# A change to a kernel

A Trainium2 kernel in raw Bass. Each change is traced through the code before it is run; then its result is given, and at the end why.

## The inputs

The reference program's inputs, by name, type and shape:

~~~text
L0_attn_x: float32 [8, 512, 512]
L0_attn_qkv_w: float32 [1536, 512]
L0_attn_qkv_norm_w: float32 [512]
L0_attn_proj_w: float32 [512, 512]
L0_attn_proj_norm_w: float32 [512]
L0_attn_norm_w: float32 [512]
L0_attn_s: float32 [16]
L0_ffn_W1: float32 [2048, 512]
L0_ffn_W2: float32 [512, 2048]
L0_ffn_W3: float32 [2048, 512]
~~~

## The kernel

This version passes the check below. Parts that the changes do not touch are left out, as marked.

~~~python
from contextlib import ExitStack
import numpy as np
import concourse.bass as bass
from concourse import mybir
ALU = mybir.AluOpType
ACT = mybir.ActivationFunctionType
AX = mybir.AxisListType
F32 = mybir.dt.float32
F16 = mybir.dt.float16
I32 = mybir.dt.int32
P = 128
EXPONENT = 0x7F800000
LN_EPS = 1e-5
RMS_EPS = float(np.finfo(np.float32).eps)
OUT_NORM_EPS = 1e-6
TINY = 1e-30
X_SCALE = 2.0 ** 11
W_SCALE = 2.0 ** 15
QKV_SCALE = 2.0 ** 6
SCORE_SCALE = 2.0 ** -20
def macaron_kernel(nc, x, qkv_w, qkv_norm_w, proj_w, proj_norm_w, norm_w, s, w1, w2, w3, out):
    B, T, D = x.shape
    H = w1.shape[0]
    HEADS = s.shape[0]
    HD = D // HEADS
    TT = T // P
    KT = D // P
    HT = H // P
    HG = P // HD
    GROUPS = HEADS // HG
    QKV_T = 3 * D // P
    PROJ_T = D // P
    QK_SCALE = float(HD) ** -0.5
    STAGES = 4
    FOURTHS = 4
    BUTTERFLIES = HT.bit_length() - 1
    assert (D, T, HG, QKV_T, PROJ_T, HT) == (512, 512, 4, 12, 4, 16)
    HID_SCALE = W_SCALE / D
    ctx = ExitStack()
    with ctx:
        def sb(name, shape, dt=F32):
            return ctx.enter_context(nc.sbuf_tensor(name, shape, dt))
        def sem(name):
            return ctx.enter_context(nc.semaphore(name))
# ... lines 45 to 54 left out
        qT = sb("qT", [P, T])
# ... lines 56 to 59 left out
        work = sb("work", [P, max(sum(sizes.values()), early_use)])
# ... lines 61 to 68 left out
        gate, hfull, qdec, flow = at["gate"], at["hfull"], at["qdec"], at["flow"]
        BLOCKS = 3
        qs = at["qs"].bitcast(F16).rearrange("p (h t) -> p h t", h=HG)
        ks = at["ks"].bitcast(F16).rearrange("p (h t) -> p h t", h=HG)
        kdec = at["kdec"].bitcast(F16).rearrange("p (a e) -> p a e", a=2)
        sc = at["sc"].bitcast(F16).rearrange("p (b a h t) -> p b a h t", b=2, a=2, h=HG)
        q_parts = sc[:, 0].rearrange("p a h t -> p a (h t)")
        k_parts = sc[:, 1].rearrange("p a h t -> p a (h t)")
        def values(buffer):
            return buffer.rearrange("p t d -> p (t d)").bitcast(F16).rearrange("p (t g a e) -> p t g a e", t=TT, g=GROUPS, a=2)
        state = at["state"].rearrange("p (c e) -> p c e", c=TT - 1)
# ... lines 80 to 128 left out
        def bank(name):
            return ctx.enter_context(nc.psum_tensor(name, [P, 512], F32))
# ... lines 131 to 145 left out
        q_hi, q_lo, q_dec = sem("q_hi"), sem("q_lo"), sem("q_dec")
        q_moved, k_moved = sem("q_moved"), sem("k_moved")
        k_hi, k_lo, kd_hi, kd_lo = sem("k_hi"), sem("k_lo"), sem("kd_hi"), sem("kd_lo")
# ... lines 149 to 165 left out
        def feed_forward(which, slots):
            steps = []
            for j in range(HT):
                steps += [("gate", j)] + slots.get(3 * j, []) + [("lin", j)] + slots.get(3 * j + 1, [])
                if j:
                    steps += [("down", j - 1)]
                steps += [("low", j)] + slots.get(3 * j + 2, [])
            return steps + [("down", HT - 1)] + slots.get(3 * HT, []) + [("resid", (which, t)) for t in range(TT)]
        def norm_steps(which):
            pre = [("stat", which)] + [("prep", (which, t)) for t in range(3)]
            tr0 = [("turn", (which, 0)), ("prep", (which, 3)), ("turn", (which, 1))]
            tr1 = [("turn", (which, 2)), ("turn", (which, 3))]
            return pre, tr0, tr1
        def add(slots, at, steps):
            slots.setdefault(at, []).extend(steps)
        def attention_slots(at):
            slots = {}
            pre, tr0, tr1 = norm_steps("qkv")
            add(slots, at, tr0)
            add(slots, at + 1, tr1)
            for t in range(TT):
                add(slots, at + 3 + t // 2, [("v", t)])
            at += 7
            for g in range(GROUPS):
                b = at + (3 + TT) * g
                add(slots, b - 3, [("q", g)])
                add(slots, b - 2, [("qlow", g), ("k", g)])
                add(slots, b - 1, [("klow", g), ("kturn", g)])
                add(slots, b, [("score", (g, 0)), ("kv", g)])
                add(slots, b + 1, [("score", (g, 1)), ("state", g)])
                for c in range(TT):
                    add(slots, b + 2 + c, [("pv", (g, c))] + ([("score", (g, c + 2))] if c < TT - 2 else []))
            at += (3 + TT) * (GROUPS - 1) + 1 + TT
            pre, tr0, tr1 = norm_steps("o")
            add(slots, at + 1, [("ostat", 0), ("ostat", 1)])
            add(slots, at + 3, [("ostat", 2), ("ostat", 3)])
            add(slots, at + 5, pre)
            add(slots, at + 7, tr0)
            add(slots, at + 8, tr1)
            add(slots, at + 9, [("proj", 0), ("proj", 1)])
            add(slots, at + 10, [("proj", 2), ("proj", 3)])
            pre, tr0, tr1 = norm_steps("ffn2")
            add(slots, at + 11, pre)
            add(slots, at + 13, tr0)
            add(slots, at + 14, tr1)
            assert at + 14 <= 3 * HT
            return slots
        def second_slots():
            slots = {}
            pre, tr0, tr1 = norm_steps("ffn1")
            add(slots, 10, pre)
            add(slots, 14, tr0)
            add(slots, 15, tr1)
            add(slots, 40, norm_steps("qkv")[0])
            return slots
        def last_attention_slots():
            slots = attention_slots(1)
            return {**slots, 0: norm_steps("qkv")[0]}
        def first_steps():
            pre, tr0, tr1 = norm_steps("ffn1")
            steps = [("wsum", 0), ("wsum", 1), pre[0], ("wscale", 0)] + pre[1:] + tr0
            steps += tr1 + [("wprep", 0), ("wprep", 1)]
            steps += [("wturn", 0), ("wprep", 2), ("wturn", 1), ("wprep", 3), ("wsum", 2), ("wsum", 3), ("wscale", 1)]
            flies = [(t, st) for t in range(KT) for st in range(BUTTERFLIES)]
            n_pre, n_tr0, n_tr1 = norm_steps("next")
            for j in range(HT):
                steps += [("gate", j)]
# ... lines 233 to 239 left out
                if j < HT - 1:
                    steps += [("wturn", 2 * j + 3)]
                if j < HT - 2:
                    steps += [("wprep", 2 * j + 5)]
                if j < HT - 4 and j % 2:
                    steps += [("wscale", (j + 3) // 2)]
                if 0 < j <= 2 * KT:
                    steps += [("w2sum", j - 1)]
                steps += [("fly", f) for f in flies[2 * j:2 * j + 2]]
                if j >= 3 and j % 3 == 0 and j <= 3 * FOURTHS:
                    steps += [("qsum", j // 3 - 1)]
                if j == HT - 3:
                    steps += [("wtop", 0), ("qmean", 0)]
                steps += [("low", j)]
            for j in range(HT + 1):
                if j < HT:
                    steps += [("w2turn", j)]
                if j:
                    steps += [("w2had", j - 1)]
            slots = {0: n_pre, 2: n_tr0, 3: n_tr1, 4: [("decay", 0)], 5: [("qscale", 0)], 6: [("qprep", 0), ("qscale", 1)]}
            for r in range(8):
                slots[7 + r] = [("qturn", r)]
                if r < 6:
                    slots[7 + r] = [("qscale", r + 2)] + slots[7 + r]
                if r < 7:
                    slots[7 + r] += [("qprep", r + 1)]
            for j in range(HT):
                steps += [("down", j)] + slots.get(j, [])
            return steps + [("resid", ("ffn1", t)) for t in range(TT)]
        FIRST = first_steps()
        WITH_ATTENTION = feed_forward("ffn1", attention_slots(0))
        SECOND = feed_forward("ffn2", second_slots())
        SECOND_WITH_ATTENTION = feed_forward("ffn2", last_attention_slots())
        LAST = feed_forward("ffn2", {})
        NORM = norm_steps("qkv")[0]
        def bank_use(step, arg):
            if step == "turn":
                return arg[1] % 2, 2
            if step == "v":
# ... lines 279 to 288 left out
        def count_uses(steps):
            fills, copies, uses, before = [0, 0], [0, 0], {}, {}
            for step, arg in steps:
                before[step, arg] = tuple(copies)
                use = bank_use(step, arg)
                if use:
                    uses[step, arg] = (use[0], fills[use[0]])
                    fills[use[0]] += 1
                    copies[use[0]] += use[1]
                elif step == "pv":
                    uses[step, arg] = uses["pv", (arg[0], 0)]
            return uses, before, tuple(fills), tuple(copies)
        USES = {id(x): count_uses(x) for x in (FIRST, WITH_ATTENTION, SECOND, SECOND_WITH_ATTENTION, LAST, NORM)}
        class Place:
            def __init__(self, steps, fills, copies, ffn=0, attn=0, norm=None, stats=None, block=0, loaded=0, x2=x2, y=yt, x=None):
                self.steps, self.ffn, self.attn, self.norm, self.stats = steps, ffn, attn, norm or {}, stats or {}
                self.uses, self.before, self.all_fills, self.all_copies = USES[id(steps)]
                self.fills, self.copies, self.x2, self.y = fills, copies, x2, y
                self.x, self.block, self.loaded = x, block, loaded
                self.which = "ffn1" if steps is FIRST or steps is WITH_ATTENTION else "ffn2"
            def filled(self, step, arg):
                b, n = self.uses[step, arg]
                return b, self.fills[b] + (n + 1)
            def copied(self, step, arg, b):
                return self.copies[b] + self.before[step, arg][b]
            def after(self):
                return ([a + n for a, n in zip(self.fills, self.all_fills)],
                        [a + n for a, n in zip(self.copies, self.all_copies)])
        def known_zero(v):
            return isinstance(v, int) and v <= 0
# ... lines 319 to 327 left out
            def first_of(i):
                before = i - 1
                m, m_ln = before * 4 + 2, before * 3 + 2
                a = Place(WITH_ATTENTION, [fills[b] + before * per_fill[b] for b in range(2)],
                          [copies[b] + before * per_copy[b] for b in range(2)], ffn=2 * i - 1, attn=before,
                          norm={"qkv": m, "o": m + 1, "ffn2": m + 2}, stats={"qkv": m_ln, "ffn2": m_ln + 1},
                          block=i, loaded=i)
                run(a)
                return a.after(), m + 2, m_ln + 1
# ... lines 337 to 346 left out
        def attention_buffers(place):
            return place.x or (place.x2, place.y)
        def norm_source(place, which):
            return {"ffn1": xin, "next": x_next, "qkv": x1}.get(which) or attention_buffers(place)[0]
        def norm_target(place, which):
            return xt if which in ("ffn1", "next") else attention_buffers(place)[1]
        def hidden(place, j):
            return first_hid[j] if place.steps is FIRST else hid[:, j % 2]
        block = ctx.enter_context(nc.Block())
        @block.sync
        def _(sp):
            def load_chunk(j):
                for m, mat in enumerate((w1, w3)):
                    sp.dma_start(stage[:, j % STAGES, m, :], mat[P * j:P * (j + 1), :]).then_inc(w_loaded[j % STAGES], 16)
            def load_quarter(q, dst, done):
                src = qkv_w[q * D:(q + 1) * D, :] if q < 3 else proj_w
                sp.dma_start(dst, src.rearrange("(c p) d -> p c d", p=P)).then_inc(done, 16)
            def load_w2(t):
                sp.dma_start(w2n[:, t, :], w2[P * t:P * (t + 1), :]).then_inc(w2_loaded[t], 16)
# ... lines 366 to 369 left out
            for j in range(STAGES, HT):
# ... lines 371 to 376 left out
                if j == 10:
                    sp.dma_start(x_next, x[1].rearrange("(t p) d -> p t d", p=P)).then_inc(x_next_loaded, 16)
                    for dst, src in ((qnw_row, qkv_norm_w), (nw_row, norm_w), (pw_row, proj_norm_w), (s_row, s)):
                        sp.dma_start(dst[:], src.rearrange("(a n) -> a n", a=1).partition_broadcast(P)).then_inc(rows_loaded, 16)
                if j >= 9 and j % 3 == 0:
                    q = j // 3 - 2
# ... lines 383 to 408 left out
            def link(ins):
                chain[0] += 1
                ins.then_inc(pool_chain, 1)
                pool.wait_ge(pool_chain, chain[0])
# ... lines 413 to 466 left out
                        nc.gpsimd.iota(tiny[:, 0:1], [[0, 1]], base=P, channel_multiplier=-1,
                                       allow_small_or_imprecise_dtypes=True).then_inc(decay_numbers, 1)
                        pool.wait_ge(decay_exp, 1)
                        nc.gpsimd.affine_select(out=mask[:], in_=mask[:], pattern=[[0, HEADS], [1, P]], compare_op=ALU.is_ge,
                                                fill=0.0, base=0, channel_multiplier=-1).then_inc(decay_exp, 1)
            program(pool, run)
        @block.scalar
        def _(act):
            act.wait_ge(pool_const, 1)
            nc.scalar.copy(ident16[:], ident[:]).then_inc(act_const, 1)
            act.wait_ge(dve_const, 1)
            squares = [(act_const, 1)]
            def sum_squares(v, out, done):
                act.wait_ge(*squares[-1])
                nc.scalar.activation(junk[:], v, ACT.Square, accum_out=out).then_inc(done, 1)
                squares.append((done, 1 + sum(1 for d, _ in squares if d is done)))
            def run(place):
                n = place.ffn
                for step, arg in place.steps:
                    if step == "wsum":
                        j = arg
                        act.wait_ge(w_loaded[j % STAGES], 32 * (j // STAGES + 1))
                        for m in range(2):
                            sum_squares(stage[:, j % STAGES, m, :], row_ss[:, j, m:m + 1], w_ss)
                    elif step == "w2sum":
# ... lines 492 to 501 left out
                    elif step == "w2turn":
# ... lines 503 to 507 left out
                        else:
                            act.wait_ge((hfull_ready, lo_ready)[j], HT)
                        nc.scalar.copy(w2c[j % 2], a_bank[b][:]).then_inc(a_free[b], 1)
                    elif step == "w2had":
                        j = arg
# ... lines 513 to 526 left out
                    elif step == "qscale":
                        act.wait_ge(q_scales, 1)
                        for r in (2 * arg, 2 * arg + 1):
                            act.wait_ge(wst_loaded[r // 4], 16)
                            part = 6 if r < QKV_T else 7
                            nc.scalar.activation(wst[:, r, :], wst[:, r, :], ACT.Copy, scale=tiny[:, part:part + 1]).then_inc(q_scaled, 1)
                    elif step == "gate":
                        j = arg
# ... lines 535 to 540 left out
                    elif step == "lin":
# ... lines 542 to 547 left out
                        elif j != 1 and not known_zero(n * (HT - 1) + max(j - 1, 0)):
                            act.wait_ge(d_step, n * (HT - 1) + max(j - 1, 0))
                        nc.scalar.copy(hidden(place, j)[:, 0, :], hfull).then_inc(hi_ready, 1)
                    elif step == "turn":
                        which, t = arg
# ... lines 553 to 555 left out
                                       a_bank[b][:].rearrange("p (k t) -> p k t", k=KT)).then_inc(a_free[b], 1)
                    elif step == "qturn":
                        b, fill = place.filled(step, arg)
                        act.wait_ge(a_ready[b], fill)
                        dst, r = (wqkv, 2 * arg) if 2 * arg < QKV_T else (wproj, 2 * arg - QKV_T)
                        nc.scalar.copy(dst[:, :, P * r:P * (r + 2)].rearrange("p k (a t) -> p a k t", a=2),
                                       a_bank16[b]).then_inc(a_free[b], 1)
                    elif step == "q":
                        b, fill = place.filled(step, arg)
                        act.wait_ge(a_ready[b], fill)
                        ag = place.attn * GROUPS + arg
                        if not known_zero(ag):
                            act.wait_ge(q_lo, ag)
                            act.wait_ge(q_dec, ag)
                        nc.scalar.mul(qT[:], a_bank[b][:], QKV_SCALE / X_SCALE).then_inc(a_free[b], 1)
                        act.wait_ge(a_free[b], place.copied(step, arg, b) + 1)
                        nc.scalar.copy(q_parts[:, 0, :], qT[:]).then_inc(q_hi, 1)
                    elif step == "k":
                        b, fill = place.filled(step, arg)
                        ag = place.attn * GROUPS + arg
                        act.wait_ge(a_ready[b], fill)
                        if not known_zero(ag):
                            act.wait_ge(sc_lo, TT * ag)
                        nc.scalar.mul(flow, a_bank[b][:], QKV_SCALE / X_SCALE).then_inc(a_free[b], 1)
                        act.wait_ge(a_free[b], place.copied(step, arg, b) + 1)
                        nc.scalar.copy(k_parts[:, 0, :], flow).then_inc(k_hi, 1)
                    elif step == "v":
                        t = arg
                        b, fill = place.filled(step, arg)
                        act.wait_ge(a_ready[b], fill)
                        if t == 0 and not known_zero(place.attn) and place.x is None:
                            act.wait_ge(y_stored, 16 * place.attn)
                        nc.scalar.mul(values(attention_buffers(place)[0])[:, t, :, 0, :],
                                      a_bank[b][:].rearrange("p (g e) -> p g e", g=GROUPS), QKV_SCALE / X_SCALE).then_inc(a_free[b], 1)
                    elif step == "kturn":
                        b, _ = place.filled(step, arg)
                        act.wait_ge(a_free[b], place.copied(step, arg, b) + 1)
                        nc.scalar.copy(kdec[:, 0, :], flow[:, 0:(TT - 1) * P]).then_inc(kd_hi, 1)
                    elif step == "score":
                        g, c = arg
                        b, _ = place.filled(step, arg)
                        act.wait_ge(a_free[b], place.copied(step, arg, b) + 1)
                        nc.scalar.copy(sc[:, c % 2, 0], flow.rearrange("p (h t) -> p h t", h=HG)).then_inc(sc_hi, 1)
                    elif step == "pv" and arg[1] == TT - 1:
                        g = arg[0]
# ... lines 601 to 606 left out
        @block.vector
        def _(dve):
            chain = [0]
            def link(ins):
                chain[0] += 1
                ins.then_inc(dve_chain, 1)
                dve.wait_ge(dve_chain, chain[0])
            def power(out, in_, flip):
                if flip:
                    return nc.vector.tensor_scalar(out.bitcast(I32), in_.bitcast(I32), EXPONENT, EXPONENT,
                                                   ALU.bitwise_and, ALU.bitwise_xor)
                return nc.vector.tensor_scalar(out.bitcast(I32), in_.bitcast(I32), EXPONENT, None, ALU.bitwise_and)
            def move(parts, dst, blocks, part):
                for i in blocks:
                    for h in range(HG):
                        ins = nc.vector.tensor_copy(dst[HD * i:HD * (i + 1), h, :], parts[HD * h:HD * (h + 1), part, :])
                return ins
            def inverse_norm(out, ss):
                link(nc.vector.tensor_scalar(out.bitcast(I32), ss.bitcast(I32), 24, None, ALU.logical_shift_right))
                return nc.vector.tensor_scalar(out.bitcast(I32), out.bitcast(I32), -float(1 << 23), float(189 << 23),
                                               ALU.mult, ALU.add)
            dve.wait_ge(pool_const, 4)
            ip, ij = junk[:, 2 * P:3 * P].bitcast(I32), junk[:, 3 * P:4 * P].bitcast(I32)
            link(nc.vector.tensor_tensor(ip, ip, ij, ALU.bitwise_and))
            for shift in (4, 2, 1):
                link(nc.vector.tensor_scalar(ij, ip, shift, None, ALU.logical_shift_right))
                link(nc.vector.tensor_tensor(ip, ip, ij, ALU.bitwise_xor))
            link(nc.vector.tensor_scalar(ip, ip, 1, None, ALU.bitwise_and))
# ... lines 635 to 640 left out
            def run(place):
                n, a = place.ffn, place.attn
                for step, arg in place.steps:
# ... lines 644 to 658 left out
                    elif step == "wturn":
                        j, m = divmod(arg, 2)
                        b, fill = place.filled(step, arg)
                        dst = (w1t, w3t)[m][:, :, :, P * j:P * (j + 1)]
                        dve.wait_ge(a_ready[b], fill)
                        dve.wait_ge(a_free[b], place.copied(step, arg, b) + 1)
                        nc.vector.tensor_tensor(dst[:, 1], a_bank[b][:].rearrange("p (k h) -> p k h", k=KT), dst[:, 0],
                                                ALU.subtract).then_inc(a_free[b], 1)
                    elif step == "wtop":
                        dve.wait_ge(w_sc, HT // 2)
                        link(nc.vector.tensor_tensor(f2[:], rows[:, 1, :, 0], rows[:, 1, :, 1], ALU.mult))
                        nc.vector.tensor_reduce(tops[:, 0:1], f2[:], AX.X, ALU.max)
                        dve.wait_ge(w2_ss, 4 * KT)
                        link(nc.vector.tensor_reduce(tiny[:, 11:11 + KT], ss2[:], AX.X, ALU.add))
                        nc.vector.tensor_reduce(tops[:, 1:2], tiny[:, 11:11 + KT], AX.X, ALU.max).then_inc(w2_tops, 1)
                        dve.wait_ge(w2_all, 1)
                        link(inverse_norm(tiny[:, 5:6], top_all[:, 1:2]))
                        link(power(tiny[:, 4:5], top_all[:, 0:1], True))
                        link(nc.vector.tensor_tensor(tiny[:, 5:6], tiny[:, 5:6], tiny[:, 4:5], ALU.mult))
                        link(nc.vector.tensor_scalar(tiny[:, 5:6], tiny[:, 5:6], 2.0 * HID_SCALE / 2.0 ** 6 * W_SCALE, None, ALU.mult))
                        nc.vector.tensor_scalar(f2[:], f2[:], tiny[:, 5:6], 0.25 / HID_SCALE, ALU.mult, ALU.mult).then_inc(w2_f, 1)
                        link(nc.vector.reciprocal(ffn_unscale[:], tiny[:, 5:6]))
                        link(nc.vector.tensor_scalar(ffn_unscale[:], ffn_unscale[:], 0.5 / float(np.sqrt(H)), None, ALU.mult))
                    elif step == "w2had":
                        j = arg
                        dve.wait_ge(w2_hi, j + 1)
                        nc.vector.scalar_tensor_tensor(out=w2t[:, 1, j, :], in0=had_bank[j % 2][:], scalar=f2[:, j:j + 1],
                                                       in1=w2t[:, 0, j, :], op0=ALU.mult, op1=ALU.subtract).then_inc(w2_lo, 1)
                    elif step == "decay":
# ... lines 688 to 694 left out
                        nc.vector.tensor_reduce(decay_bound[:], s_row[:], AX.X, ALU.max).then_inc(decay_fit, 1)
                        dve.wait_ge(decay_fit, 1)
                        nc.vector.tensor_scalar(decay_bound[:], decay_bound[:], 0.0, None, ALU.max)
                        dve.wait_ge(decay_numbers, 3)
                        nc.vector.tensor_scalar(junk[:, 0:P], junk[:, 0:P], 0.0, None, ALU.max).then_inc(decay_rates, 1)
                        for i, row in ((1, qnw_row), (2, pw_row)):
                            link(nc.vector.tensor_reduce(tiny[:, i:i + 1], row[:], AX.X, ALU.max, apply_absolute_value=True))
                            link(nc.vector.tensor_scalar(tiny[:, i:i + 1], tiny[:, i:i + 1], TINY, None, ALU.max))
                            link(power(tiny[:, i:i + 1], tiny[:, i:i + 1], True))
                            link(nc.vector.tensor_scalar(tiny[:, i:i + 1], tiny[:, i:i + 1], 0.25, None, ALU.mult))
                            link(nc.vector.tensor_scalar(row[:], row[:], tiny[:, i:i + 1], None, ALU.mult))
                            link(nc.vector.reciprocal(tiny[:, 8 + i:9 + i], tiny[:, i:i + 1]))
                        dve.wait_ge(decay_top, 1)
                        link(power(decay_bound[:], decay_bound[:], True))
                        link(nc.vector.tensor_scalar(decay_bound[:], decay_bound[:], 0.25, None, ALU.mult))
                        dve.wait_ge(act_const, 2)
                        nc.vector.tensor_scalar(lam_rev[:], lam_rev[:], decay_bound[:], None, ALU.mult)
                        dve.wait_ge(decay_exp, 2)
                        nc.vector.tensor_scalar(mask[:], mask[:], decay_bound[:], None, ALU.mult).then_inc(decay_fit, 1)
                        dve.wait_ge(q_scales, 1)
                        nc.vector.tensor_scalar(proj_scale[:], tiny[:, 4:5], tiny[:, 10:11], 1.0 / X_SCALE, ALU.mult, ALU.mult)
                        link(nc.vector.tensor_scalar(tiny[:, 8:9], tiny[:, 3:4], tiny[:, 9:10], None, ALU.mult))
                        link(nc.vector.reciprocal(o_scale[:], decay_bound[:]))
                        link(nc.vector.tensor_scalar(o_scale[:], o_scale[:], QK_SCALE / (QKV_SCALE ** 3 * SCORE_SCALE), None, ALU.mult))
                        link(nc.vector.tensor_scalar(o_scale[:], o_scale[:], tiny[:, 8:9], tiny[:, 8:9], ALU.mult, ALU.mult))
# ... lines 720 to 738 left out
                    elif step == "low":
                        j = arg
                        dve.wait_ge(hi_ready, n * HT + (j + 1))
                        parts = hidden(place, j)
                        nc.vector.tensor_tensor(parts[:, 1, :], hfull, parts[:, 0, :], ALU.subtract).then_inc(lo_ready, 1)
                    elif step == "resid":
                        which, t = arg
# ... lines 746 to 749 left out
                        nc.vector.scalar_tensor_tensor(out=dst[:, t, :], in0=d_bank[t][:], scalar=ffn_unscale[:],
                                                       in1=src[:, t, :], op0=ALU.mult, op1=ALU.add).then_inc(res_done, 1)
                    elif step == "stat" and arg != "o":
                        m, m_ln = place.norm[arg], place.stats[arg]
# ... lines 754 to 763 left out
                        for t in range(TT):
                            nc.vector.bn_stats(stat[:, t, :], src[:, t, :]).then_inc(ln_stats, 1)
                        dve.wait_ge(ln_stats, TT * (m_ln + 1))
                        even, odd = stat[:, 0:TT, 1], stat[:, 0:TT, 4]
# ... lines 768 to 783 left out
                    elif step == "ostat":
                        t = arg
                        src = attention_buffers(place)[0]
                        dve.wait_ge(a_free[1], place.copied(step, arg, 1))
                        nc.vector.bn_stats(stat[:, t, :], src[:, t, :]).then_inc(o_stats, 1)
                        nc.vector.tensor_tensor(src[:, t, :], src[:, t, :], nw_row[:], ALU.mult).then_inc(o_scaled, 1)
                        dve.wait_ge(o_scaled, TT * a + (t + 1))
                        nc.vector.bn_stats(stat[:, TT + t, :], src[:, t, :]).then_inc(o_stats, 1)
                    elif step == "stat":
                        m = place.norm[arg]
# ... lines 794 to 839 left out
                    elif step == "qsum":
                        dve.wait_ge(qst_loaded, 16 * (arg + 1))
                        nc.vector.tensor_reduce(asum[:, 4 * arg:4 * arg + 4], qst, AX.X, ALU.add,
                                                apply_absolute_value=True).then_inc(q_sum, 1)
                    elif step == "qmean":
                        dve.wait_ge(q_all, 1)
                        nc.vector.tensor_reduce(tiny[:, 3:4], asum_all[:, 0:QKV_T], AX.X, ALU.add)
                        link(nc.vector.tensor_reduce(tiny[:, 4:5], asum_all[:, QKV_T:QKV_T + PROJ_T], AX.X, ALU.add))
                        nc.vector.tensor_scalar(tiny[:, 3:4], tiny[:, 3:4], 1.0 / (3 * D * D), 1e-5, ALU.mult, ALU.max)
                        link(nc.vector.tensor_scalar(tiny[:, 4:5], tiny[:, 4:5], 1.0 / (D * D), 1e-5, ALU.mult, ALU.max))
                        nc.vector.reciprocal(tiny[:, 6:8], tiny[:, 3:5]).then_inc(q_scales, 1)
                    elif step == "qlow":
                        ag = a * GROUPS + arg
                        dve.wait_ge(q_hi, ag + 1)
                        nc.vector.tensor_tensor(q_parts[:, 1, :], qT[:], q_parts[:, 0, :], ALU.subtract).then_inc(q_lo, 1)
                        move(q_parts, qs, (0, 2), 0)
                        dve.wait_ge(q_lo, ag + 1)
                        move(q_parts, qs, (1,), 1).then_inc(q_moved, 1)
                    elif step == "klow":
                        ag = a * GROUPS + arg
                        dve.wait_ge(k_hi, ag + 1)
                        nc.vector.tensor_tensor(k_parts[:, 1, :], flow, k_parts[:, 0, :], ALU.subtract).then_inc(k_lo, 1)
                        move(k_parts, ks, (0, 1), 0)
                        dve.wait_ge(k_lo, ag + 1)
                        move(k_parts, ks, (2,), 1).then_inc(k_moved, 1)
                    elif step == "v":
                        t = arg
                        b, fill = place.filled(step, arg)
                        dve.wait_ge(a_ready[b], fill)
                        dve.wait_ge(a_free[b], place.copied(step, arg, b) + 1)
                        v = values(attention_buffers(place)[0])[:, t]
                        nc.vector.scalar_tensor_tensor(out=v[:, :, 1, :], in0=a_bank[b][:].rearrange("p (g e) -> p g e", g=GROUPS),
                                                       scalar=QKV_SCALE / X_SCALE, in1=v[:, :, 0, :], op0=ALU.mult,
                                                       op1=ALU.subtract).then_inc(a_free[b], 1)
                    elif step == "kturn":
                        g = arg
                        ag = a * GROUPS + g
                        b, fill = place.filled(step, arg)
                        dve.wait_ge(a_ready[b], fill)
                        dve.wait_ge(k_lo, ag + 1)
                        dec = lam_rev[:, HG * g:HG * (g + 1)]
                        for c in range(TT - 1):
# ... lines 882 to 885 left out
                        ins.then_inc(a_free[b], 1)
                        dve.wait_ge(kd_hi, ag + 1)
                        nc.vector.tensor_tensor(kdec[:, 1, :], flow[:, 0:(TT - 1) * P], kdec[:, 0, :], ALU.subtract).then_inc(kd_lo, 1)
                    elif step == "score":
                        g, c = arg
# ... lines 891 to 895 left out
                        else:
                            dve.wait_ge(kd_lo, a * GROUPS + (g + 1))
                        masked = flow.rearrange("p (h t) -> p h t", h=HG)
                        nc.vector.scalar_tensor_tensor(out=masked, in0=a_bank[b][:].rearrange("p (h t) -> p h t", h=HG),
# ... lines 900 to 910 left out
                    elif step == "state":
                        g = arg
                        ag = a * GROUPS + g
                        b, _ = place.filled("kv", g)
                        dve.wait_ge(a_free[b], place.copied("kv", g, b) + 1)
                        for c in range(1, TT - 1):
                            if c > 1:
                                dve.wait_ge(state_done, (TT - 2) * ag + (c - 1))
                            nc.vector.scalar_tensor_tensor(out=state[:, c, :], in0=state[:, c - 1, :], scalar=lam_T[:, g:g + 1],
                                                           in1=state[:, c, :], op0=ALU.mult, op1=ALU.add).then_inc(state_done, 1)
                    elif step == "proj":
                        t = arg
# ... lines 923 to 929 left out
        def _(pe):
            pe.wait_ge(pool_const, 1)
            pe.wait_ge(act_const, 1)
            def take(place, step, arg):
                b, _ = place.uses[step, arg]
                free = place.copied(step, arg, b)
                if not known_zero(free):
                    pe.wait_ge(a_free[b], free)
                return b
            def landed(place, step, arg, b):
                free = place.copied(step, arg, b)
                if not known_zero(free):
                    pe.wait_ge(a_free[b], free)
            def run(place):
                n = place.ffn
                for step, arg in place.steps:
                    if step == "wturn":
                        b = take(place, step, arg)
                        pe.wait_ge(w_norm, arg + 1)
                        for k in range(KT):
                            ins = nc.tensor.transpose(a_bank[b][:, P * k:P * (k + 1)], cent[:, arg % 2, P * k:P * (k + 1)], ident[:])
                        ins.then_inc(a_ready[b], 1)
                    elif step == "w2turn":
                        j = arg
                        b = take(place, step, arg)
                        pe.wait_ge(w2_but, KT)
                        for t in range(KT):
                            ins = nc.tensor.transpose(a_bank[b][:, P * t:P * (t + 1)], w2n[:, t, P * j:P * (j + 1)], ident[:])
                        ins.then_inc(a_ready[b], 1)
                    elif step == "w2had":
                        j = arg
                        b, _ = place.uses["w2turn", j]
                        pe.wait_ge(a_free[b], place.copied("w2turn", j, b) + 1)
                        pe.wait_ge(dve_const, 2)
                        if j >= 2:
                            pe.wait_ge(w2_lo, j - 1)
                        else:
                            pe.wait_ge((gate_ready, hfull_ready)[j], HT)
                        nc.tensor.matmul(had_bank[j % 2][:], hadamard[:], w2c[j % 2], start=True, stop=True).then_inc(w2_had, 1)
                    elif step in ("gate", "lin"):
# ... lines 970 to 975 left out
                        if place.steps is FIRST:
                            tile = 2 * j + (step == "lin")
                            pe.wait_ge(a_free[tile % 2], place.copied("wturn", tile, tile % 2) + 2)
                        if not known_zero(n * HT + j):
                            pe.wait_ge(gate_ready if step == "gate" else hfull_ready, n * HT + j)
                        for k in range(KT):
                            for wp, xp in ((0, 0), (0, 1), (1, 0)):
# ... lines 983 to 985 left out
                    elif step == "down":
                        j = arg
                        parts = hidden(place, j)
                        pe.wait_ge(lo_ready, n * HT + (j + 1))
                        if place.steps is FIRST:
                            pe.wait_ge(w2_lo, j + 1)
                        if j == 0 and not known_zero(n):
                            pe.wait_ge(res_done, n * TT)
                        for t in range(TT):
                            for hp, wp in ((0, 0), (0, 1), (1, 0)):
# ... lines 996 to 1001 left out
                    elif step == "turn":
                        which, t = arg
                        m = place.norm[which]
                        b = take(place, step, arg)
                        pe.wait_ge(ln_norm, TT * m + (t + 1))
                        for k in range(KT):
                            ins = nc.tensor.transpose(a_bank[b][:, P * k:P * (k + 1)], cent[:, t % 3, P * k:P * (k + 1)], ident[:])
                        ins.then_inc(a_ready[b], 1)
                    elif step == "qturn":
                        b = take(place, step, arg)
                        pe.wait_ge(q_tern, 2 * (arg + 1))
                        for r in range(2):
                            for k in range(KT):
# ... lines 1015 to 1028 left out
                    elif step in ("q", "k"):
# ... lines 1030 to 1033 left out
                        for k in range(KT):
                            for part in range(2):
                                ins = nc.tensor.matmul(a_bank[b][:], wqkv[:, k, col:col + P], src[:, part, k, :],
                                                       start=(k == 0 and part == 0), stop=(k == KT - 1 and part == 1))
                        ins.then_inc(a_ready[b], 1)
                    elif step == "kturn":
                        b = take(place, step, arg)
                        pe.wait_ge(a_free[0], place.copied("k", arg, 0) + 1)
                        for c in range(TT - 1):
                            ins = nc.tensor.transpose(a_bank[b][:, P * c:P * (c + 1)], flow[:, P * c:P * (c + 1)], ident[:])
                        ins.then_inc(a_ready[b], 1)
                    elif step == "score":
                        g, c = arg
                        b = take(place, step, arg)
                        if c == 0:
                            pe.wait_ge(q_moved, place.attn * GROUPS + (g + 1))
                            pe.wait_ge(k_moved, place.attn * GROUPS + (g + 1))
                        for h in range(HG):
                            ins = nc.tensor.matmul(a_bank[b][:, P * h:P * (h + 1)], ks[0:BLOCKS * HD, h, P * c:P * (c + 1)],
                                                   qs[0:BLOCKS * HD, h, P * c:P * (c + 1)], start=True, stop=True)
                        ins.then_inc(a_ready[b], 1)
                    elif step == "kv":
                        g = arg
                        b = take(place, step, arg)
                        pe.wait_ge(kd_lo, place.attn * GROUPS + (g + 1))
                        if g == 0:
                            pe.wait_ge(a_free[1 - b], place.copied("v", TT - 2, 1 - b) + 2)
                        v = values(attention_buffers(place)[0])
                        for c in range(TT - 1):
# ... lines 1063 to 1066 left out
                    elif step == "pv":
                        g, c = arg
                        b = place.uses[step, arg][0]
                        if c == 0:
                            take(place, step, arg)
                        pe.wait_ge(sc_lo, TT * (place.attn * GROUPS + g) + (c + 1))
                        if c:
                            if c == 1:
                                pe.wait_ge(q_dec, place.attn * GROUPS + (g + 1))
                            if c >= 2:
                                pe.wait_ge(state_done, (TT - 2) * (place.attn * GROUPS + g) + (c - 1))
                            nc.tensor.matmul(a_bank[b][:, P * c:P * (c + 1)], qdec[:, P * c:P * (c + 1)], state[:, c - 1, :],
                                             start=False, stop=False, skip_group_check=True)
# ... lines 1080 to 1101 left out
_INS = ["L0_attn_x", "L0_attn_qkv_w", "L0_attn_qkv_norm_w", "L0_attn_proj_w", "L0_attn_proj_norm_w", "L0_attn_norm_w",
        "L0_attn_s", "L0_ffn_W1", "L0_ffn_W2", "L0_ffn_W3"]
def kernel(**inputs):
# ... lines 1105 to 1110 left out
    for name in _INS:
        a = _np.ascontiguousarray(inputs[name])
        arrays[f"in_{name}_dram"] = a
        args.append(nc.dram_tensor(f"in_{name}_dram", a.shape, _mybir.dt.from_np(a.dtype), kind="ExternalInput").ap())
    args.append(nc.dram_tensor("out_0_dram", inputs["L0_attn_x"].shape, _mybir.dt.float32, kind="ExternalOutput").ap())
# ... lines 1116 to 1118 left out
~~~

## The check

Each version is built for the chip and then run in the instruction-level simulator with its race detector on. The run must end, and the outputs must be finite and agree with the reference within bounds. A version can fail by a data race, a semaphore race, a deadlock, NaN or inf, wrong values, a read of memory that it has not written, or a refusal by the build. The simulator fills memory that was never written with NaN and refuses most reads of bytes that still belong to an earlier tile. The race detector takes semaphore waits and drains, with what follows from them, as order. Queue order serves between TensorE's matmuls and transposes, except in the row-tile case below; on another engine it does not order a compute instruction's write after an earlier compute instruction's read, whatever the distance. It also counts as data races, when nothing orders them, two engines on one PSUM bank and 32-partition quadrant, reads included; two matmuls from different row tiles of one tiling mode into one bank and quadrant; and two Pool instructions in which different Q7 cores both read or both write the same 16 partitions, the cores being counted from each operand's start partition. A wait on an engine's compute instruction covers its earlier compute instructions. Most reads of SBUF or PSUM bytes last written under another tensor's name are refused, padding included.

## Change 1, to the kernel above

~~~diff
--- before.py
+++ after.py
@@ -191,8 +191,8 @@
                 add(slots, b - 3, [("q", g)])
                 add(slots, b - 2, [("qlow", g), ("k", g)])
                 add(slots, b - 1, [("klow", g), ("kturn", g)])
-                add(slots, b, [("score", (g, 0)), ("kv", g)])
-                add(slots, b + 1, [("score", (g, 1)), ("state", g)])
+                add(slots, b, [("score", (g, 0))])
+                add(slots, b + 1, [("kv", g), ("score", (g, 1)), ("state", g)])
                 for c in range(TT):
                     add(slots, b + 2 + c, [("pv", (g, c))] + ([("score", (g, c + 2))] if c < TT - 2 else []))
             at += (3 + TT) * (GROUPS - 1) + 1 + TT
@@ -216,7 +216,11 @@
             add(slots, 10, pre)
             add(slots, 14, tr0)
             add(slots, 15, tr1)
-            add(slots, 40, norm_steps("qkv")[0])
+            pre = norm_steps("qkv")[0]
+            add(slots, 35, pre[:1])
+            add(slots, 38, pre[1:2])
+            add(slots, 41, pre[2:3])
+            add(slots, 44, pre[3:])
             return slots
         def last_attention_slots():
             slots = attention_slots(1)
@@ -249,20 +253,24 @@
                 if j >= 3 and j % 3 == 0 and j <= 3 * FOURTHS:
                     steps += [("qsum", j // 3 - 1)]
                 if j == HT - 3:
-                    steps += [("wtop", 0), ("qmean", 0)]
+                    steps += [("wtop", 0)]
+                if j == HT - 1:
+                    steps += [("qmean", 0), ("wfit", 0)]
                 steps += [("low", j)]
             for j in range(HT + 1):
                 if j < HT:
                     steps += [("w2turn", j)]
                 if j:
                     steps += [("w2had", j - 1)]
-            slots = {0: n_pre, 2: n_tr0, 3: n_tr1, 4: [("decay", 0)], 5: [("qscale", 0)], 6: [("qprep", 0), ("qscale", 1)]}
+            slots = {0: n_pre, 2: n_tr0, 3: n_tr1, 4: [("decay", 0)], 5: [("qscale", 0)],
+                     6: [("qprep", 0), ("qscale", 1)]}
             for r in range(8):
                 slots[7 + r] = [("qturn", r)]
                 if r < 6:
                     slots[7 + r] = [("qscale", r + 2)] + slots[7 + r]
                 if r < 7:
                     slots[7 + r] += [("qprep", r + 1)]
+            add(slots, 14, [("fit", 0)])
             for j in range(HT):
                 steps += [("down", j)] + slots.get(j, [])
             return steps + [("resid", ("ffn1", t)) for t in range(TT)]
@@ -476,6 +484,10 @@
             nc.scalar.copy(ident16[:], ident[:]).then_inc(act_const, 1)
             act.wait_ge(dve_const, 1)
             squares = [(act_const, 1)]
+            def move_high(src, dst):
+                for h in range(HG):
+                    ins = nc.scalar.copy(dst[0:HD, h, :], src[HD * h:HD * (h + 1), :])
+                return ins
             def sum_squares(v, out, done):
                 act.wait_ge(*squares[-1])
                 nc.scalar.activation(junk[:], v, ACT.Square, accum_out=out).then_inc(done, 1)
@@ -565,20 +577,23 @@
                         act.wait_ge(a_ready[b], fill)
                         ag = place.attn * GROUPS + arg
                         if not known_zero(ag):
-                            act.wait_ge(q_lo, ag)
+                            act.wait_ge(q_moved, 2 * ag)
                             act.wait_ge(q_dec, ag)
                         nc.scalar.mul(qT[:], a_bank[b][:], QKV_SCALE / X_SCALE).then_inc(a_free[b], 1)
                         act.wait_ge(a_free[b], place.copied(step, arg, b) + 1)
                         nc.scalar.copy(q_parts[:, 0, :], qT[:]).then_inc(q_hi, 1)
+                        move_high(qT, qs).then_inc(q_moved, 1)
                     elif step == "k":
                         b, fill = place.filled(step, arg)
                         ag = place.attn * GROUPS + arg
                         act.wait_ge(a_ready[b], fill)
                         if not known_zero(ag):
+                            act.wait_ge(k_moved, 2 * ag)
                             act.wait_ge(sc_lo, TT * ag)
                         nc.scalar.mul(flow, a_bank[b][:], QKV_SCALE / X_SCALE).then_inc(a_free[b], 1)
                         act.wait_ge(a_free[b], place.copied(step, arg, b) + 1)
                         nc.scalar.copy(k_parts[:, 0, :], flow).then_inc(k_hi, 1)
+                        move_high(flow, ks).then_inc(k_moved, 1)
                     elif step == "v":
                         t = arg
                         b, fill = place.filled(step, arg)
@@ -616,10 +631,9 @@
                     return nc.vector.tensor_scalar(out.bitcast(I32), in_.bitcast(I32), EXPONENT, EXPONENT,
                                                    ALU.bitwise_and, ALU.bitwise_xor)
                 return nc.vector.tensor_scalar(out.bitcast(I32), in_.bitcast(I32), EXPONENT, None, ALU.bitwise_and)
-            def move(parts, dst, blocks, part):
-                for i in blocks:
-                    for h in range(HG):
-                        ins = nc.vector.tensor_copy(dst[HD * i:HD * (i + 1), h, :], parts[HD * h:HD * (h + 1), part, :])
+            def move(parts, dst, i, part):
+                for h in range(HG):
+                    ins = nc.vector.tensor_copy(dst[HD * i:HD * (i + 1), h, :], parts[HD * h:HD * (h + 1), part, :])
                 return ins
             def inverse_norm(out, ss):
                 link(nc.vector.tensor_scalar(out.bitcast(I32), ss.bitcast(I32), 24, None, ALU.logical_shift_right))
@@ -671,6 +685,7 @@
                         dve.wait_ge(w2_ss, 4 * KT)
                         link(nc.vector.tensor_reduce(tiny[:, 11:11 + KT], ss2[:], AX.X, ALU.add))
                         nc.vector.tensor_reduce(tops[:, 1:2], tiny[:, 11:11 + KT], AX.X, ALU.max).then_inc(w2_tops, 1)
+                    elif step == "wfit":
                         dve.wait_ge(w2_all, 1)
                         link(inverse_norm(tiny[:, 5:6], top_all[:, 1:2]))
                         link(power(tiny[:, 4:5], top_all[:, 0:1], True))
@@ -704,6 +719,7 @@
                             link(nc.vector.tensor_scalar(tiny[:, i:i + 1], tiny[:, i:i + 1], 0.25, None, ALU.mult))
                             link(nc.vector.tensor_scalar(row[:], row[:], tiny[:, i:i + 1], None, ALU.mult))
                             link(nc.vector.reciprocal(tiny[:, 8 + i:9 + i], tiny[:, i:i + 1]))
+                    elif step == "fit":
                         dve.wait_ge(decay_top, 1)
                         link(power(decay_bound[:], decay_bound[:], True))
                         link(nc.vector.tensor_scalar(decay_bound[:], decay_bound[:], 0.25, None, ALU.mult))
@@ -852,16 +868,16 @@
                         ag = a * GROUPS + arg
                         dve.wait_ge(q_hi, ag + 1)
                         nc.vector.tensor_tensor(q_parts[:, 1, :], qT[:], q_parts[:, 0, :], ALU.subtract).then_inc(q_lo, 1)
-                        move(q_parts, qs, (0, 2), 0)
+                        move(q_parts, qs, 2, 0)
                         dve.wait_ge(q_lo, ag + 1)
-                        move(q_parts, qs, (1,), 1).then_inc(q_moved, 1)
+                        move(q_parts, qs, 1, 1).then_inc(q_moved, 1)
                     elif step == "klow":
                         ag = a * GROUPS + arg
                         dve.wait_ge(k_hi, ag + 1)
                         nc.vector.tensor_tensor(k_parts[:, 1, :], flow, k_parts[:, 0, :], ALU.subtract).then_inc(k_lo, 1)
-                        move(k_parts, ks, (0, 1), 0)
+                        move(k_parts, ks, 1, 0)
                         dve.wait_ge(k_lo, ag + 1)
-                        move(k_parts, ks, (2,), 1).then_inc(k_moved, 1)
+                        move(k_parts, ks, 2, 1).then_inc(k_moved, 1)
                     elif step == "v":
                         t = arg
                         b, fill = place.filled(step, arg)
@@ -1046,8 +1062,8 @@
                         g, c = arg
                         b = take(place, step, arg)
                         if c == 0:
-                            pe.wait_ge(q_moved, place.attn * GROUPS + (g + 1))
-                            pe.wait_ge(k_moved, place.attn * GROUPS + (g + 1))
+                            pe.wait_ge(q_moved, 2 * (place.attn * GROUPS + (g + 1)))
+                            pe.wait_ge(k_moved, 2 * (place.attn * GROUPS + (g + 1)))
                         for h in range(HG):
                             ins = nc.tensor.matmul(a_bank[b][:, P * h:P * (h + 1)], ks[0:BLOCKS * HD, h, P * c:P * (c + 1)],
                                                    qs[0:BLOCKS * HD, h, P * c:P * (c + 1)], start=True, stop=True)
~~~

### Trace

1. Hunks in order.
   - `attention_slots`: `("kv", g)` goes from slot b to slot b+1, before `score (g,1)`.
   - `second_slots`: the four qkv norm steps go from slot 40 to slots 35, 38, 41 and 44.
   - `first_steps`: `wtop` stays at j = 13, `qmean` moves to j = 15, and a new `wfit` follows it. A new `fit` joins slot 14.
   - Scalar: new `move_high`, used in `q` (qT to qs) and in `k` (flow to ks), incrementing `q_moved` and `k_moved`. `q` waits `q_moved` 2\*ag instead of `q_lo`, and `k` gains `k_moved` 2\*ag.
   - Vector: `move` takes one block, `wtop` is cut at `wfit`, `decay` is cut at `fit`, and `qlow`/`klow` drop block 0.
   - Tensor: the `score` waits double.

2. Sizes. HG = 4 gives HD = 32, so GROUPS = 4 and b = 7+7g (at=0), that is 7, 14, 21, 28. PE order in a group: q at b-3, k at b-2, kturn at b-1, score 0 at b, then kv and score 1 at b+1, and pv from b+2. `count_uses` recomputes uses and copies from the list, so kv's counts follow its new place. `state` still comes after kv and waits `place.copied("kv", g, b) + 1`. `bank_use` is partly left out, so kv's bank is not visible. Nothing printed breaks here.

3. Split norm steps in `second_slots`. The old place was slot 40 and the new places are 35 to 44, all after the ffn1 turns at 14 and 15 and before the final resid steps. The order stat, prep 0, 1, 2 is kept. The prep code is left out, but the list order between these norms is unchanged.

4. New operands. `nc.scalar.copy(dst[0:HD, h, :], src[HD * h:HD * (h + 1), :])` reads fp32 SBUF at partitions 0, 32, 64, 96 and writes fp16 SBUF at partition 0. ScalarE reads and writes SBUF. Values: the old block 0 took part 0 of q_parts, which is the fp16 copy of qT. The new one casts qT directly, so it is the same number. Block coverage for q is 0 (ACT), 2 and 1 (DVE). For k it is 0 (ACT), 1 and 2 (DVE). All 96 rows read by `ks[0:BLOCKS * HD]` are written.

5. Counts on `q_moved` and `k_moved`. Each group adds one from ACT and one from DVE. Before group ag ACT waits 2\*ag, so neither engine's next increment can arrive early. At ag = 0 the wait is for 0, which holds nothing back. At ag = 1 the wait is 2, and PE's score waits 2 for group 0 and 4 for group 1. PE's wait needs both increments of its own group, so no other increment can stand in.

6. Does ACT overwrite qs or ks while PE still reads them for the previous group? Score (g-1,3) is at slot b-4 and q at b-3. ACT waits `a_ready[b]` for the q fill, a TensorE instruction issued after those score matmuls, and that wait covers them. The same holds for k.

7. Does the dropped `q_lo` wait leave qT or q_parts open? DVE's last `q_moved` increment in group ag-1 follows the `q_lo` subtraction and both moves, so waiting 2\*ag covers those reads. `q_dec` is kept, so qT is closed.

8. Now flow in `k`. ACT runs `nc.scalar.copy(k_parts[:, 0, :], flow).then_inc(k_hi, 1)` and then `move_high(flow, ks).then_inc(k_moved, 1)`. The four new reads of flow come after the `k_hi` increment. Who writes flow next, and does that writer wait for `k_moved`?

9. DVE's `kturn` consumes the transposed bank. Its inner lines are left out, but after `ins.then_inc(a_free[b], 1)` ACT copies `flow[:, 0:(TT - 1) * P]` into `kdec[:, 0, :]` and DVE subtracts from the same flow. So the result of the bank times `dec` is in flow, columns 0 to 383. The loop is not touched by the diff, and before the change all `k_moved` increments were DVE's own.

10. Waits ahead of that write: `klow` waits `k_hi` ag+1 and `k_lo` ag+1; `kturn` waits `a_ready[b]` and `k_lo`. `k_hi` covers ACT only as far as the k_parts copy. `k_lo` is DVE's own. `a_ready` comes from PE's transposes, which waited `a_free[0]` at copied("k")+1, the `scalar.mul` that precedes move_high. PE's `take` waits only for copies listed earlier. None reaches move_high.

11. Could a feed-forward step between k and kturn order it? For g = 1, k is in slot 12 (after gate 4) and kturn in slot 13 (after lin 4). ACT's lin 4 copy into hi does come after k, but DVE waits for that `hi_ready` in `low` 4, after slot 13. For g = 2, k is in slot 19 (after lin 6), and low 6 waits for a copy ACT issued before k. pv (g-1,3) shares slot b-2 but is listed before k. Thus the ACT reads of flow and the DVE write of flow are unordered. DVE's `score` writes flow too, but behind PE's doubled `k_moved` wait, so that one is ordered.

12. `qmean` and `wfit`. The old order was wtop's tail, which writes `tiny[:, 4:5]` through `power`, then `qmean`, which puts the projection mean there. The new list is `("qmean", 0), ("wfit", 0)`, so the `power` result lands last. `fit` then computes `proj_scale` from `tiny[:, 4:5]`, and no printed line restores it. The projection scale therefore holds an unrelated power of two: finite, but wrong. The reciprocal's read of `tiny[:, 3:5]` is ordered before that overwrite, since `inverse_norm` is linked in between.

13. `fit` at slot 14 comes after the last qscale and qturn. Its waits on `decay_top`, `act_const` and `decay_exp` are met by Pool and ACT lines largely left out, so whether one of those blocks on `decay_fit` 2 too early is not visible.

14. Weighing. Two faults stand. The unordered flow accesses in the first attention pass do not depend on timing for a detector that takes only waits and drains as order. The overwritten `tiny[:, 4:5]` would show only when outputs are compared. The race should be met first, so the forecast is a data race on flow between ACT's `move_high` and DVE's `kturn`, with wrong values as the second candidate.

Verdict before the run: it fails with a data race (chance of passing: 3 in 100).

### Result

The version failed with a data race.

~~~text
RaceCondition: Single-core race (core 0)
WRITE(work) without proper synchronization with prior op READ(work) which is Activation instruction #221, but this WRITE is only synchronized with Activation instructions through #220.
Prior Instruction I-939 : ACT TensorCopy out=[dt.float16@work_set+18432:[[26624, 32], [1, 512]]] in=[dt.float32@work_set+11136:[[13312, 32], [1, 512]]] 
Current Instruction I-2914 : DVE TensorTensor wait:S[k_lo]>=R[DVE_tmp_2886] out=[dt.float32@work_set+11136:[[13312, 128], [1, 128]]] in=[dt.float32@a_bank1_set:[[512, 128], [1, 128]], dt.float32@lam_rev_set:[[16, 128], [1, 4], [0, 32]]] op=AluOpType.mult 
~~~

## Trying a fix

Steps 8 to 11 found it: I-939, Activation #221, is a `move_high(flow, ks)` read; I-2914 is `kturn`'s DVE multiply into `flow`, synchronized through #220 only. It needs both `k_moved` increments first. Step 12's `tiny[:, 4:5]` overwrite needs `wfit` before `qmean`.

~~~diff
--- before.py
+++ after.py
@@ -256,5 +256,5 @@
                     steps += [("wtop", 0)]
                 if j == HT - 1:
-                    steps += [("qmean", 0), ("wfit", 0)]
+                    steps += [("wfit", 0), ("qmean", 0)]
                 steps += [("low", j)]
             for j in range(HT + 1):
@@ -894,4 +894,5 @@
                         dve.wait_ge(a_ready[b], fill)
                         dve.wait_ge(k_lo, ag + 1)
+                        dve.wait_ge(k_moved, 2 * (ag + 1))
                         dec = lam_rev[:, HG * g:HG * (g + 1)]
                         for c in range(TT - 1):
~~~

The doubled `k_moved` count includes ACT's four reads of `flow`, and both increments come from work issued before `kturn`, so no deadlock follows. ACT's next `k` waits for the same count before adding more. With `qmean` last, `tiny[:, 4:5]` again holds the projection mean for `fit`. The left-out Pool lines and the bank uses of the moved `kv` remain the risk, but a pass is likely. Chance of passing: 85 in 100.

The patched version passed the check.

The pass confirms that DVE's wait for `k_moved` closes the race, and the patched version was not run on a chip. The patch cures the fault and keeps `move_high` on ACT. It orders `kturn`'s multiply after ACT's four copies. The race needs only ACT's increment, but the shared count does not tell which engine added to it, so the wait takes both, DVE's own block moves included. Putting `wfit` before `qmean` rests on the code: no run tested that hunk alone.

## Why change 1 failed

The rule that decides the case is the check's: between engines only waits and drains, with what follows from them, give order. In the passing kernel DVE itself made block 0 from `k_parts`, and ACT's reads of `flow` in `k` ended with the copy that increments `k_hi`. The Trainium skill's architecture page also calls unsynchronised access to one memory a real hazard, so the values could be wrong on a chip too.

The trace in hindsight. Steps 8 to 11 decided it, and they hold; step 10 listed the waits and found that none reaches `move_high`. Step 9 inferred the `kturn` write from left-out lines, and the message confirms it. Step 11 worked out groups 1 and 2 only. Groups 0 and 3, where gate 2 and gate 9 stand between `k` and `kturn`, were not traced, and the message is about group 0: its `lam_rev` operand starts at column 0. The failing run stopped at the race and gave no comparison of outputs, so it says nothing of step 12's second fault; the patched version lists `("wfit", 0), ("qmean", 0)` and does not have it. Step 13's doubt about `decay_fit` rests on left-out lines; the patched version keeps `fit` in slot 14 and ran to the end, so nothing blocked there.

To carry over. When a copy moves to another engine and reads a scratch buffer after the increment that used to close that engine's reads, check that the next write to the buffer is ordered after the new read, by a wait for an increment on it, on a later compute instruction of its engine or on a drain behind it, directly or through other waits, or, where the reading engine also makes that write, by a drain.
